# A change to a kernel

A Trainium2 kernel in Tile for eight cores. Each change is traced through the code before it is run; then its result is given, and at the end why.

## The inputs

From the reference program:

~~~python
kernel_name = 'mk_adaln_d1_jaxref_r4_281666'
~~~

The reference program's inputs, by name, type and shape, before any split over the cores:

~~~text
L0_attn_x: bfloat16 [1, 4096, 256]
L0_attn_Wq: bfloat16 [256, 256]
L0_attn_bq: bfloat16 [256]
L0_attn_Wk: bfloat16 [2, 256, 256]
L0_attn_bk: bfloat16 [2, 256]
L0_attn_Wv: bfloat16 [2, 256, 256]
L0_attn_bv: bfloat16 [2, 256]
L0_attn_Wo: bfloat16 [256, 256]
L0_attn_bo: bfloat16 [256]
L0_attn_ln_g: bfloat16 [256]
L0_attn_ln_b: bfloat16 [256]
L0_ffn_gate_w: bfloat16 [256, 8]
L0_ffn_bias: bfloat16 [8]
L0_ffn_up_w: bfloat16 [8, 256, 1024]
L0_ffn_up_b: bfloat16 [8, 1024]
L0_ffn_down_w: bfloat16 [8, 1024, 256]
L0_ffn_down_b: bfloat16 [8, 256]
L0_ffn_sw_up: bfloat16 [256, 1024]
L0_ffn_sb_up: bfloat16 [1024]
L0_ffn_sw_down: bfloat16 [1024, 256]
L0_ffn_sb_down: bfloat16 [256]
L0_c: bfloat16 [1, 256]
L0_wmod: bfloat16 [256, 1536]
~~~

## The kernel

This version passes the check below.

~~~python
import concourse.bass as bass
from concourse import mybir
from concourse.libnrt import PhysicalAddress, get_dma_mask_from_physical, logical_to_physical_core_id
F32 = mybir.dt.float32
BF = mybir.dt.bfloat16
I32 = mybir.dt.int32
U32 = mybir.dt.uint32
ACT = mybir.ActivationFunctionType
ALU = mybir.AluOpType
AX = mybir.AxisListType
ET = mybir.EngineType
GROUPS = [list(range(8))]
def input_shard_spec():
    return {"L0_attn_x": (None, ("core_a", "core_b", "hbm"), None)}
def kernel(tc, ins, outs):
    nc = tc.nc
    with (
        tc.sbuf_pool(name="sb", bufs=1) as sb,
        tc.sbuf_pool(name="wk", bufs=2) as wk,
        tc.psum_pool(name="ps", bufs=2) as ps,
        tc.manual_schedule(engines={ET.PE, ET.Activation, ET.DVE, ET.Pool}),
    ):
        _body(tc, nc, ins, outs[0], sb, wk, ps)
def _body(tc, nc, I, out, sb, wk, ps):
    V, S, G, P = nc.vector, nc.scalar, nc.gpsimd, nc.tensor
    def T(shape, dt, name):
        return sb.tile(shape, dt, name=name)
    def PS(tag, name, dt=F32):
        return ps.tile([128, 512 if dt == F32 else 1024], dt, name=name, tag=tag, bufs=4 if tag == "v" else 2)
    def MM(o, l, r, start=True, stop=True, **k):
        return P.matmul(o, lhsT=l, rhs=r, start=start, stop=stop, **k)
    cc_ = T([128, 2], BF, "ccol")
    nc.scalar.dma_start(out=cc_[:], in_=I["L0_c"].rearrange("o (k p) -> p (o k)", p=128), allow_slow_non_contiguous=True)
    x = T([128, 4, 256], BF, "x")
    nc.sync.dma_start(out=x[:], in_=I["L0_attn_x"][0].rearrange("(p t) c -> p t c", t=4))
    W = T([128, 6, 2, 256], BF, "W")
    nc.sync.dma_start(out=W[:, 0:2], in_=I["L0_attn_Wk"].rearrange("j (k p) c -> p j k c", p=128))
    wmod = T([128, 2, 1536], BF, "wmod")
    wmv = I["L0_wmod"].rearrange("(k p) n -> p k n", p=128)
    nc.sync.dma_start(out=wmod[:, :, 0:768], in_=wmv[:, :, 0:768])
    nc.sync.dma_start(out=W[:, 2:4], in_=I["L0_attn_Wv"].rearrange("j (k p) c -> p j k c", p=128))
    nc.sync.dma_start(out=W[:, 5], in_=I["L0_attn_Wo"].rearrange("(k p) c -> p k c", p=128))
    nc.sync.dma_start(out=W[:, 4], in_=I["L0_attn_Wq"].rearrange("(k p) c -> p k c", p=128))
    nc.sync.dma_start(out=wmod[:, :, 768:1536], in_=wmv[:, :, 768:1536])
    swu = T([128, 2, 1024], BF, "swu")
    nc.sync.dma_start(out=swu[:], in_=I["L0_ffn_sw_up"].rearrange("(k p) n -> p k n", p=128))
    swd = T([128, 8, 256], BF, "swd")
    nc.sync.dma_start(out=swd[:], in_=I["L0_ffn_sw_down"].rearrange("(k p) n -> p k n", p=128))
    gw = T([128, 2, 8], BF, "gw")
    nc.sync.dma_start(out=gw[:], in_=I["L0_ffn_gate_w"].rearrange("(k p) e -> p k e", p=128))
    gbr = T([128, 8], BF, "gbr")
    nc.sync.dma_start(out=gbr[:], in_=I["L0_ffn_bias"].rearrange("(o c) -> o c", o=1).to_broadcast([128, 8]))
    rows = T([72, 128], BF, "rows")
    nc.sync.dma_start(out=rows[0:64, :], in_=I["L0_ffn_up_b"].rearrange("e (a b) -> (e a) b", b=128))
    nc.sync.dma_start(out=rows[64:72, :], in_=I["L0_ffn_sb_up"].rearrange("(a b) -> a b", b=128))
    db = T([9, 256], BF, "db")
    nc.sync.dma_start(out=db[0:8, :], in_=I["L0_ffn_down_b"][:, :])
    nc.sync.dma_start(out=db[8:9, :], in_=I["L0_ffn_sb_down"].rearrange("(o c) -> o c", o=1))
    ones = T([128, 128], BF, "ones")
    G.memset(ones[:], 1.0)
    bq5 = T([128, 1280], BF, "bq5")
    V.memset(bq5[:, 0:512], 0.0)
    V.memset(bq5[:, 512:1280], 0.0)
    e0 = T([128, 128], BF, "e0")
    G.memset(e0[:], 0.0)
    G.memset(e0[0:1, :], 1.0)
    G.dma_start(out=bq5[0:1, 0:512], in_=I["L0_attn_bk"].rearrange("(o j) c -> o (j c)", o=1))
    id16 = T([128, 128], BF, "id16")
    G.affine_select(out=id16[:], in_=ones[:], pattern=[[-1, 128]], compare_op=ALU.is_equal, fill=0.0, base=0, channel_multiplier=1)
    epsc = T([128, 1], F32, "epsc")
    G.memset(epsc[:], 1e-5)
    half = T([128, 1], F32, "half")
    G.memset(half[:], 0.5)
    mhalf = T([128, 2], F32, "mhalf")
    G.memset(mhalf[:], -0.5)
    G.dma_start(out=bq5[0:1, 512:1024], in_=I["L0_attn_bv"].rearrange("(o j) c -> o (j c)", o=1))
    vecs = T([128, 6], BF, "vecs")
    G.dma_start(out=vecs[:, 0:2], in_=I["L0_attn_ln_g"].rearrange("(k p) -> p k", p=128), allow_slow_non_contiguous=True)
    def warm(n, tag="s"):
        pwarm = PS(tag, "pwarm")
        for _ in range(n):
            MM(pwarm[:].rearrange("p (a b) -> p a b", b=128), ones[:], ones[:].unsqueeze(1).to_broadcast([128, 4, 128]))
    warm(6)
    sc = T([128, 2], BF, "sc")
    S.activation(sc[:], cc_[:], ACT.Silu)
    scf = T([128, 2], F32, "scf")
    st1 = T([128, 4, 6], F32, "st1")
    ag1 = T([128, 4, 2], F32, "ag1")
    ve1 = T([128, 4], F32, "ve1")
    rs1 = T([128, 4], F32, "rs1")
    xn = T([128, 4, 256], BF, "xn")
    for h in (0, 2):
        for t in (h, h + 1):
            V.bn_stats(st1[:, t], x[:, t])
        for t in (h, h + 1):
            V.bn_aggr(ag1[:, t], st1[:, t])
        V.tensor_scalar(ve1[:, h:h + 2], ag1[:, h:h + 2, 1], 1e-5, None, ALU.add)
        G.tensor_tensor(rs1[:, h:h + 2], ve1[:, h:h + 2], mhalf[:], ALU.pow)
    WT = T([128, 2, 4, 256], BF, "WT")
    WqT = T([128, 2, 256], BF, "WqT")
    WoT = T([128, 2, 256], BF, "WoT")
    def wprep(j, src, tag="v"):
        pw = PS(tag, "pw")
        pw3 = pw[:].rearrange("p (a b) -> p a b", b=256)
        for ch in range(2):
            for dh in range(2):
                o = pw3[:, ch, dh * 128:(dh + 1) * 128]
                dg = (ch == dh) and j < 5
                MM(o, src[:, dh, ch * 128:(ch + 1) * 128], id16[:], start=True, stop=not dg)
                if dg:
                    MM(o, id16[:], id16[:], start=False, stop=True)
        return pw3
    pks = [PS("v", "pk") for _ in range(2)]
    for t in range(2):
        MM(pks[t][:], e0[:], bq5[:, 0:512], start=True, stop=False)
    for j in range(2):
        S.copy(WT[:, :, j], wprep(j, W[:, j]))
    mod = T([128, 12], F32, "mod")
    pm = PS("k", "pm")
    def modcols(lo, hi):
        for i in range(lo, hi):
            for k in range(2):
                MM(pm[:, i:i + 1], wmod[:, k, i * 128:(i + 1) * 128], sc[:, k:k + 1], start=(k == 0), stop=(k == 1))
    modcols(0, 6)
    S.copy(mod[:, 0:2], pm[:, 0:2])
    S.activation(mod[:, 2:4], pm[:, 2:4], ACT.Identity, bias=1.0)
    S.copy(mod[:, 4:6], pm[:, 4:6])
    gg = T([128, 2], F32, "gg")
    gsg = T([128, 2], F32, "gsg")
    gmg = T([128, 2], F32, "gmg")
    G.tensor_scalar(gsg[:], mod[:, 4:6], 0.0, 2.0, ALU.is_ge, ALU.mult)
    G.tensor_scalar(gsg[:], gsg[:], 1.0, None, ALU.subtract)
    G.tensor_tensor(gmg[:], mod[:, 4:6], gsg[:], ALU.mult)
    G.tensor_scalar(gmg[:], gmg[:], 0.25, None, ALU.max)
    G.tensor_tensor(gg[:], gmg[:], gsg[:], ALU.mult)
    G.dma_start(out=bq5[0:1, 1024:1280], in_=I["L0_attn_bq"].rearrange("(o c) -> o c", o=1))
    for t in range(4):
        V.tensor_scalar(xn[:, t], x[:, t], ag1[:, t, 0:1], rs1[:, t:t + 1], ALU.subtract, ALU.mult)
    hT = T([128, 2, 512], BF, "hT")
    phs = [PS("s", "ph", BF) for _ in range(2)]
    for h in range(2):
        for k in range(2):
            for t in (2 * h, 2 * h + 1):
                P.transpose(phs[k][:, t * 128:(t + 1) * 128], xn[:, t, k * 128:(k + 1) * 128], id16[:])
        if h == 0:
            for t in (2, 3):
                pk = PS("v", "pk")
                pks.append(pk)
                MM(pk[:], e0[:], bq5[:, 0:512], start=True, stop=False)
        cs = slice(h * 256, (h + 1) * 256)
        S.activation(hT[:, 0, cs], phs[0][:, cs], ACT.Identity, bias=mod[:, 0:1], scale=mod[:, 2:3])
        V.tensor_scalar(hT[:, 1, cs], phs[1][:, cs], mod[:, 3:4], mod[:, 1:2], ALU.mult, ALU.add)
    kk = T([128, 4, 512], BF, "kk")
    vv = T([128, 4, 512], BF, "vv")
    ss = T([128, 4, 32], F32, "ss")
    rss = T([128, 4, 32], F32, "rss")
    nk = T([128, 4, 32], F32, "nk")
    rk = T([128, 4, 32], F32, "rk")
    qr = T([128, 4, 256], BF, "qr")
    q5 = T([128, 4, 256], BF, "q5")
    qs = T([128, 4, 256], BF, "qs")
    qh = T([128, 4, 256], BF, "qh")
    kr = [wk.tile([128, 512], BF, name="kr", tag="kr", bufs=4) for _ in range(4)]
    sq = [wk.tile([128, 512], BF, name="sq", tag="sq", bufs=4) for _ in range(4)]
    def h16(ap):
        return ap.rearrange("p (a b) -> p a b", b=16)
    def qf(tl, h):
        return tl[:, 2 * h:2 * h + 2].rearrange("p a b -> p (a b)")
    def projx(pp, t, rhs, last=True):
        for k in range(2):
            MM(pp, hT[:, k, t * 128:(t + 1) * 128], rhs[k], start=False, stop=(last and k == 1))
    krhs = [WT[:, k, 0:2].rearrange("p a b -> p (a b)") for k in range(2)]
    vrhs = [WT[:, k, 2:4].rearrange("p a b -> p (a b)") for k in range(2)]
    ws5 = T([128, 2, 256], BF, "ws5")
    for t in range(4):
        projx(pks[t][:], t, krhs)
        S.activation(kr[t][:], pks[t][:], ACT.Silu)
    for k in range(2):
        V.tensor_scalar(ws5[:, k], W[:, 5, k], gg[:, k:k + 1], None, ALU.mult)
    lnf = T([128, 2], F32, "lnf")
    V.tensor_copy(lnf[:], vecs[:, 0:2])
    pw3q = wprep(4, W[:, 4], "s")
    S.copy(WqT[:], pw3q)
    pw3v = [wprep(2, W[:, 2], "k"), wprep(3, W[:, 3], "k")]
    S.copy(WT[:, :, 2], pw3v[0])
    S.copy(WT[:, :, 3], pw3v[1])
    pw3o = wprep(5, ws5, "s")
    def kadd(t):
        V.tensor_scalar(kk[:, t], kr[t][:], 0.5, None, ALU.add)
    def ksq(t, e):
        e.tensor_tensor(sq[t][:], kk[:, t], kk[:, t], ALU.mult)
    def kred(t):
        V.tensor_reduce(ss[:, t], h16(sq[t][:]), AX.X, ALU.add)
    kadd(0)
    ksq(0, G)
    kadd(1)
    ksq(1, V)
    kred(1)
    kadd(2)
    mask = T([128, 8, 16], BF, "mask")
    mtmp = T([128, 8, 16], BF, "mtmp")
    G.affine_select(out=mtmp[:], in_=ones[:].rearrange("p (a b) -> p a b", b=16), pattern=[[-16, 8], [0, 16]], compare_op=ALU.is_ge, fill=0.0, base=0, channel_multiplier=1)
    ksq(2, G)
    kadd(3)
    ksq(3, V)
    kred(0)
    kred(3)
    kred(2)
    V.reciprocal(rss[:], ss[:])
    G.affine_select(out=mask[:], in_=mtmp[:], pattern=[[16, 8], [0, 16]], compare_op=ALU.is_ge, fill=0.0, base=15, channel_multiplier=-1)
    G.dma_start(out=vecs[:, 2:4], in_=I["L0_attn_ln_b"].rearrange("(k p) -> p k", p=128), allow_slow_non_contiguous=True)
    G.dma_start(out=vecs[:, 4:6], in_=I["L0_attn_bo"].rearrange("(k p) -> p k", p=128), allow_slow_non_contiguous=True)
    pqs = []
    for h in range(2):
        pq = PS("k", "pq") if h == 0 else PS("s", "pq")
        pqs.append(pq)
        for t in range(2):
            o = pq[:, t * 256:(t + 1) * 256]
            for k in range(2):
                MM(o, hT[:, k, (2 * h + t) * 128:(2 * h + t + 1) * 128], WqT[:, k], start=(k == 0), stop=False)
            MM(o, e0[:], bq5[:, 1024:1280], start=False, stop=True)
        S.activation(qf(qr, h), pq[:], ACT.Silu)
    dmy = T([128, 1], F32, "dmy")
    S.activation(dmy[:], epsc[:], ACT.Sqrt)
    S.activation(nk[:], ss[:], ACT.Sqrt)
    pvs = []
    for t in (3, 0, 1, 2):
        pv = PS("v", "pv")
        MM(pv[:], e0[:], bq5[:, 512:1024], start=True, stop=False)
        projx(pv[:], t, vrhs)
        pvs.append(pv)
    pvs = pvs[1:] + pvs[:1]
    pm2 = PS("k", "pm2")
    for i in range(6, 10):
        for k in range(2):
            MM(pm2[:, i:i + 1], wmod[:, k, i * 128:(i + 1) * 128], sc[:, k:k + 1], start=(k == 0), stop=(k == 1))
    pub = PS("k", "pub", BF)
    P.transpose(pub[:, 0:72], rows[:], id16[0:72, 0:72])
    ub = T([128, 72], F32, "ub")
    for h in range(2):
        V.tensor_scalar(qf(q5, h), qf(qr, h), 0.5, None, ALU.add)
    m01 = T([128, 2], F32, "m01")
    V.tensor_reduce(m01[:, 0:1], mask[:, 0:8:2, 0], AX.X, ALU.add)
    V.tensor_reduce(m01[:, 1:2], mask[:, 1:8:2, 0], AX.X, ALU.add)
    V.scalar_tensor_tensor(rk[:], nk[:], 1e-6, rss[:], ALU.subtract, ALU.mult)
    S.copy(vv[:, 3], pvs[3][:])
    S.copy(mod[:, 6:8], pm2[:, 6:8])
    S.activation(mod[:, 8:10], pm2[:, 8:10], ACT.Identity, bias=1.0)
    S.copy(ub[:], pub[:, 0:72])
    kh3 = T([128, 512], BF, "kh3")
    cent = T([128, 2, 256], BF, "cent")
    cbase = T([128, 256], BF, "cbase")
    G.memset(cbase[:], -1.0 / 256.0)
    for k in range(2):
        G.affine_select(out=cent[:, k], in_=cbase[:], pattern=[[-1, 256]], compare_op=ALU.not_equal, fill=255.0 / 256.0, base=128 * k, channel_multiplier=1)
    lnb = T([128, 2, 128], BF, "lnb")
    bog = T([128, 2], F32, "bog")
    dgb = T([128, 2, 128], BF, "dgb")
    G.tensor_tensor(bog[:], vecs[:, 4:6], gg[:], ALU.mult)
    for k in range(2):
        G.tensor_copy(lnb[:, k], vecs[:, 2 + k:3 + k].to_broadcast([128, 128]))
    G.tensor_tensor(h16(kh3[:]), h16(kk[:, 3]), rk[:, 3].unsqueeze(2).to_broadcast([128, 32, 16]), ALU.mult)
    S.copy(WoT[:], pw3o)
    Wg = T([128, 2, 256], BF, "Wg")
    for k in range(2):
        S.mul(Wg[:, k], pw3o[:, k], lnf[:, k:k + 1])
    pst = PS("s", "pst")
    pst3 = pst[:, 0:128].rearrange("p (g d) -> p g d", d=32)
    def vsc(t):
        V.tensor_tensor(h16(vv[:, t]), h16(pvs[t][:]), rk[:, t].unsqueeze(2).to_broadcast([128, 32, 16]), ALU.mult)
    def states(t):
        for g in range(4):
            for q in range(4):
                c = g * 128 + q * 32
                kt = kh3[:, c:c + 32] if t == 3 else kk[:, t, c:c + 32]
                MM(pst3[32 * q:32 * q + 32, g], vv[:, t, c:c + 32], kt, start=(t == 0 and g == 0), stop=(t == 2), skip_group_check=True)
    for t in range(3):
        vsc(t)
    for t in (0, 1, 3, 2):
        states(t)
    S.activation(qf(qs, 0), qf(q5, 0), ACT.Square)
    S.activation(qf(qs, 1), qf(q5, 1), ACT.Square)
    mskd = T([128, 4, 16], F32, "mskd")
    mine = T([128, 4, 16], BF, "mine")
    V.tensor_scalar(mskd[:], pst3[:, :, 0:16], m01[:, 0:1], None, ALU.mult)
    V.scalar_tensor_tensor(mine[:], pst3[:, :, 16:32], m01[:, 1:2], mskd[:], ALU.mult, ALU.add)
    every = T([128, 8, 64], BF, "every")
    full = T([128, 8, 4, 256], BF, "full")
    with tc.collective(replica_groups=GROUPS, shared_outs=[every[:]], sems=1) as cc:
        (recv,) = cc.sems
        cc.remote_dma_broadcast_einops(every[:], mine[:].rearrange("p g d -> p (g d)"), remote_sem=recv, repeat="R p f -> S p R f")
        cc.wait_inc(recv, 16, acquire=[every[:]])
    ssq = T([128, 4, 16], F32, "ssq")
    rsq = T([128, 4, 16], F32, "rsq")
    nq = T([128, 4, 16], F32, "nq")
    rq = T([128, 4, 16], F32, "rq")
    def q16(tl, h):
        return tl[:, 2 * h:2 * h + 2].rearrange("p t (a b) -> p t a b", b=16)
    for h in range(2):
        V.tensor_reduce(ssq[:, 2 * h:2 * h + 2], q16(qs, h), AX.X, ALU.add)
    V.reciprocal(rsq[:], ssq[:])
    WX = T([128, 2, 512], BF, "WX")
    pc = PS("k", "pc")
    pc3 = pc[:].rearrange("p (a b) -> p a b", b=256)
    for m in range(2):
        for k in range(2):
            MM(pc3[:, m], cent[:, k, m * 128:(m + 1) * 128], Wg[:, k], start=(k == 0), stop=(k == 1))
    S.copy(WX[:, :, 0:256], pc3)
    pcg = PS("k", "pcg")
    for k in range(2):
        G.tensor_scalar(dgb[:, k], id16[:], bog[:, k:k + 1], None, ALU.mult)
    for o in range(2):
        for k in range(2):
            MM(pcg[:, o * 128:(o + 1) * 128], lnb[:, k], WoT[:, k, o * 128:(o + 1) * 128], start=(k == 0), stop=False)
        MM(pcg[:, o * 128:(o + 1) * 128], ones[:], dgb[:, o], start=False, stop=True)
    warm(4, "k")
    cga = T([128, 256], F32, "cga")
    S.copy(cga[:], pcg[:, 0:256])
    S.activation(nq[:], ssq[:], ACT.Sqrt)
    V.scalar_tensor_tensor(rq[:], nq[:], 1e-6, rsq[:], ALU.subtract, ALU.mult)
    def qhat(h, e):
        e.tensor_tensor(q16(qh, h), q16(q5, h), rq[:, 2 * h:2 * h + 2].unsqueeze(3).to_broadcast([128, 2, 16, 16]), ALU.mult)
    for k in range(2):
        G.tensor_copy(WX[:, k, 256:512], cent[:, k])
    qhat(0, V)
    qhat(1, G)
    xc = T([128, 4, 256], F32, "xc")
    for t in range(4):
        G.tensor_tensor(xc[:, t], x[:, t], cga[:], ALU.add)
    scb = T([128, 2, 128], BF, "scb")
    iota8 = T([128, 8], F32, "iota8")
    kc = T([128, 9], F32, "kc")
    w9b = T([128, 4, 9], BF, "w9b")
    on8 = T([128, 8], F32, "on8")
    G.iota(iota8[:], pattern=[[1, 8]], base=0, channel_multiplier=0, allow_small_or_imprecise_dtypes=True)
    G.iota(kc[:], pattern=[[1, 9]], base=1, channel_multiplier=0, allow_small_or_imprecise_dtypes=True)
    G.memset(w9b[:], 1.0)
    G.memset(on8[:], 1.0)
    for k in range(2):
        G.tensor_copy(scb[:, k], sc[:, k:k + 1].to_broadcast([128, 128]))
    G.memset(full[:], 0.0)
    pss = PS("s", "pss")
    for r in range(8):
        MM(pss[:, 0:64], id16[:], every[:, r], start=(r == 0), stop=(r == 7))
    s0 = T([128, 32], F32, "s0")
    sp = T([128, 2, 16], F32, "sp")
    V.tensor_scalar(s0[:], pss[:, 0:32], 1.0 / (4096.0 * 4096.0), None, ALU.mult)
    V.tensor_tensor(sp[:].rearrange("p a b -> p (a b)"), s0[:], pss[:, 32:64], ALU.mult)
    ST = T([128, 2, 8, 16], BF, "ST")
    for a in range(2):
        V.tensor_tensor(ST[:, a], mask[:], sp[:, a].unsqueeze(1).to_broadcast([128, 8, 16]), ALU.mult)
    qT = T([128, 4, 2, 128], BF, "qT")
    for h in range(2):
        pqt = PS("k", "pqt", BF)
        for t in range(2):
            for a in range(2):
                P.transpose(pqt[:, (2 * t + a) * 128:(2 * t + a + 1) * 128], qh[:, 2 * h + t, a * 128:(a + 1) * 128], id16[:])
        (S.copy if h == 0 else V.tensor_copy)(qT[:, 2 * h:2 * h + 2].rearrange("p t a b -> p (t a b)"), pqt[:, 0:512])
    MS = T([128, 2, 512], BF, "MS")
    for a in range(2):
        pms = PS("s", "pms")
        MM(pms[:], ST[:, a].rearrange("p a b -> p (a b)"), WX[:, a])
        for lo in (256, 0):
            (S.copy if a == 0 else V.tensor_copy)(MS[:, a, lo:lo + 256], pms[:, lo:lo + 256])
    x1 = T([128, 4, 256], F32, "x1")
    va = T([128, 4, 2], F32, "va")
    stv = T([128, 6], F32, "stv")
    sdA = T([128, 4], F32, "sdA")
    rsA = T([128, 4], F32, "rsA")
    st2 = T([128, 4, 6], F32, "st2")
    ag2 = T([128, 4, 2], F32, "ag2")
    sdB = T([128, 4], F32, "sdB")
    rsB = T([128, 4], F32, "rsB")
    nbB = T([128, 4], F32, "nbB")
    xn2 = T([128, 4, 256], BF, "xn2")
    h2T = T([128, 2, 512], BF, "h2T")
    junk = T([128, 256], BF, "junk")
    pys = []
    for t in range(4):
        py = PS("v", "py")
        for lo in (256, 0):
            for a in range(2):
                MM(py[:, lo:lo + 256], qT[:, t, a], MS[:, a, lo:lo + 256], start=(a == 0), stop=(a == 1))
        pys.append(py)
        if t == 1:
            V.bn_stats(stv[:], py[:, 256:512])
            V.bn_aggr(va[:, t], stv[:])
        else:
            S.activation(junk[:], py[:, 256:512], ACT.Square, scale=0.0625, accum_out=va[:, t, 1:2])
        if t % 2 == 1:
            S.activation(sdA[:, t - 1:t + 1], va[:, t - 1:t + 1, 1], ACT.Sqrt, bias=epsc[:])
    def x1stat(t):
        V.scalar_tensor_tensor(x1[:, t], pys[t][:, 0:256], rsA[:, t:t + 1], xc[:, t], ALU.mult, ALU.add)
    def h2tr(h, ph):
        for k in range(2):
            for t in range(2):
                P.transpose(ph[k][:, t * 128:(t + 1) * 128], xn2[:, 2 * h + t, k * 128:(k + 1) * 128], id16[:])
    def h2ev(h, k, ph, e):
        o, i = h2T[:, k, h * 256:(h + 1) * 256], ph[k][:, 0:256]
        if e is S:
            S.activation(o, i, ACT.Identity, bias=mod[:, 6 + k:7 + k], scale=mod[:, 8 + k:9 + k])
        else:
            V.tensor_scalar(o, i, mod[:, 8 + k:9 + k], mod[:, 6 + k:7 + k], ALU.mult, ALU.add)
    warm(6, "s")
    V.reciprocal(rsA[:, 0:2], sdA[:, 0:2])
    x1stat(0)
    x1stat(1)
    V.bn_stats(st2[:, 0], x1[:, 0])
    V.bn_stats(st2[:, 1], x1[:, 1])
    V.bn_aggr(ag2[:, 0], st2[:, 0])
    V.reciprocal(rsA[:, 2:4], sdA[:, 2:4])
    V.bn_aggr(ag2[:, 1], st2[:, 1])
    x1stat(2)
    S.activation(sdB[:, 0:2], ag2[:, 0:2, 1], ACT.Sqrt, bias=epsc[:])
    V.reciprocal(rsB[:, 0:2], sdB[:, 0:2])
    x1stat(3)
    V.scalar_tensor_tensor(nbB[:, 0:2], ag2[:, 0:2, 0], -1.0, rsB[:, 0:2], ALU.mult, ALU.mult)
    V.bn_stats(st2[:, 2], x1[:, 2])
    for t in range(2):
        S.activation(xn2[:, t], x1[:, t], ACT.Identity, bias=nbB[:, t:t + 1], scale=rsB[:, t:t + 1])
    V.bn_stats(st2[:, 3], x1[:, 3])
    for t in (2, 3):
        V.bn_aggr(ag2[:, t], st2[:, t])
    S.activation(sdB[:, 2:4], ag2[:, 2:4, 1], ACT.Sqrt, bias=epsc[:])
    pwx = PS("k", "pwx")
    for t in range(2):
        for _ in range(2):
            MM(pwx[:].rearrange("p (a b) -> p a b", b=256), ones[:], xn2[:, t].unsqueeze(1).to_broadcast([128, 2, 256]))
    ph0 = [PS("s", "ph2", BF), PS("s", "ph2", BF)]
    h2tr(0, ph0)
    h2ev(0, 0, ph0, S)
    V.reciprocal(rsB[:, 2:4], sdB[:, 2:4])
    for t in (2, 3):
        V.tensor_scalar(xn2[:, t], x1[:, t], ag2[:, t, 0:1], rsB[:, t:t + 1], ALU.subtract, ALU.mult)
    h2ev(0, 1, ph0, V)
    ph1 = [PS("k", "ph2", BF), PS("k", "ph2", BF)]
    h2tr(1, ph1)
    h2ev(1, 0, ph1, S)
    S.activation(dmy[:], epsc[:], ACT.Gelu)
    h2ev(1, 1, ph1, V)
    pz = PS("s", "pz")
    for t in range(4):
        for k in range(2):
            MM(pz[:, t * 8:t * 8 + 8], h2T[:, k, t * 128:(t + 1) * 128], gw[:, k], start=(k == 0), stop=(k == 1))
    zz = T([128, 4, 8], F32, "zz")
    V.tensor_tensor(zz[:], pz[:, 0:32].rearrange("p (a b) -> p a b", b=8), gbr[:].unsqueeze(1).to_broadcast([128, 4, 8]), ALU.add)
    th = T([128, 4, 8], F32, "th")
    S.activation(th[:], zz[:], ACT.Tanh, scale=0.5)
    sg = T([128, 4, 8], F32, "sg")
    V.tensor_scalar(sg[:], th[:], 0.5, 0.5, ALU.mult, ALU.add)
    m8 = T([128, 4, 8], F32, "m8")
    i8 = T([128, 4, 8], U32, "i8")
    for t in range(4):
        V.max(m8[:, t], sg[:, t])
    for t in range(4):
        V.max_index(i8[:, t], m8[:, t], sg[:, t])
    fi = T([128, 4, 2], F32, "fi")
    V.tensor_copy(fi[:], i8[:, :, 0:2])
    oh = T([128, 2, 4, 8], F32, "oh")
    for s in range(2):
        V.tensor_tensor(oh[:, s], iota8[:].unsqueeze(1).to_broadcast([128, 4, 8]), fi[:, :, s:s + 1].to_broadcast([128, 4, 8]), ALU.is_equal)
    msk = T([128, 4, 8], BF, "msk")
    V.tensor_tensor(msk[:], oh[:, 0], oh[:, 1], ALU.add)
    pcnt = PS("s", "pcnt")
    pgb = PS("k", "pgb")
    ha = T([128, 8, 512], BF, "ha")
    def up(w, m, bias):
        pu = PS("v", "pu")
        for k in range(2):
            MM(pu[:], w[:, k, m * 128:(m + 1) * 128], h2T[:, k], start=(k == 0), stop=(k == 1))
        S.activation(ha[:, m], pu[:], ACT.Gelu, bias=bias[:, m:m + 1])
    def down(D, w, m, last=True):
        for t in range(4):
            MM(D[t // 2][:, (t % 2) * 256:(t % 2) * 256 + 256], ha[:, m, t * 128:(t + 1) * 128], w[:, m], start=(m == 0 and t % 2 == 0), stop=(m == 7 and last), skip_group_check=True)
    for m in range(3):
        up(swu, m, ub[:, 64:72])
    for k in range(2):
        MM(pgb[:, 0:256], scb[:, k], wmod[:, k, 1280:1536], start=(k == 0), stop=(k == 1))
    for t in range(4):
        MM(pcnt[:, 0:8], ones[:], msk[:, t], start=(t == 0), stop=(t == 3))
    av = T([128, 8], F32, "av")
    V.tensor_scalar(av[:], pcnt[:, 0:8], 0.0, None, ALU.is_gt)
    cum = T([128, 8], F32, "cum")
    V.tensor_tensor_scan(cum[:], on8[:], av[:], 0.0, ALU.mult, ALU.add)
    tv = T([128, 8], F32, "tv")
    V.tensor_tensor(tv[:], av[:], cum[:], ALU.mult)
    V.tensor_copy(kc[:, 8:9], cum[:, 7:8])
    eq = T([128, 9, 8], F32, "eq")
    V.tensor_tensor(eq[:], tv[:].unsqueeze(1).to_broadcast([128, 9, 8]), kc[:].unsqueeze(2).to_broadcast([128, 9, 8]), ALU.is_equal)
    li = T([128, 9, 8], F32, "li")
    V.tensor_tensor(li[:], eq[:], iota8[:].unsqueeze(1).to_broadcast([128, 9, 8]), ALU.mult)
    meta = T([128, 10], I32, "meta")
    lf = T([128, 9], F32, "lf")
    V.tensor_reduce(lf[:], li[:], AX.X, ALU.add)
    V.tensor_copy(meta[:, 0:9], lf[:])
    V.tensor_copy(meta[:, 9:10], cum[:, 7:8])
    den = T([128, 4, 1], F32, "den")
    V.tensor_tensor(den[:], m8[:, :, 0:1], m8[:, :, 1:2], ALU.add)
    V.tensor_scalar(den[:], den[:], 1e-6, None, ALU.add)
    V.reciprocal(den[:], den[:])
    ws = T([128, 4, 8], F32, "ws")
    V.tensor_tensor(ws[:], sg[:], den[:].to_broadcast([128, 4, 8]), ALU.mult)
    w8 = T([128, 4, 8], F32, "w8")
    V.tensor_tensor(w8[:], ws[:], msk[:], ALU.mult)
    V.tensor_copy(w9b[:, :, 0:8], w8[:])
    ubt = T([128, 8, 8, 8], F32, "ubt")
    V.tensor_tensor(ubt[:], eq[:, 0:8].unsqueeze(2).to_broadcast([128, 8, 8, 8]), ub[:, 0:64].rearrange("p (e m) -> p m e", m=8).unsqueeze(1).to_broadcast([128, 8, 8, 8]), ALU.mult)
    ubs = T([128, 8, 8], F32, "ubs")
    V.tensor_reduce(ubs[:], ubt[:], AX.X, ALU.add)
    wst = T([128, 4, 9, 8], F32, "wst")
    V.tensor_tensor(wst[:], eq[:].unsqueeze(1).to_broadcast([128, 4, 9, 8]), w8[:].unsqueeze(2).to_broadcast([128, 4, 9, 8]), ALU.mult)
    wsel = T([128, 4, 9], F32, "wsel")
    V.tensor_reduce(wsel[:], wst[:], AX.X, ALU.add)
    gb = T([128, 256], F32, "gb")
    gsgn = T([128, 256], F32, "gsgn")
    gmag = T([128, 256], F32, "gmag")
    V.tensor_scalar(gsgn[:], pgb[:, 0:256], 0.0, 2.0, ALU.is_ge, ALU.mult)
    V.tensor_scalar(gsgn[:], gsgn[:], 1.0, None, ALU.subtract)
    V.tensor_tensor(gmag[:], pgb[:, 0:256], gsgn[:], ALU.mult)
    V.scalar_tensor_tensor(gb[:], gmag[:], 0.25, gsgn[:], ALU.max, ALU.mult)
    why = "the list holds expert indices 0..7"
    wu = [T([128, 2, 1024], BF, f"wu{k}") for k in range(8)]
    wd = [T([128, 8, 256], BF, f"wd{k}") for k in range(8)]
    def load_expert(k, u=None, d=None):
        r = nc.values_load(meta[0:1, k:k + 1], engines=[ET.SP], min_val=0, max_val=7, skip_runtime_bounds_check_because=why)
        if u is not None:
            nc.sync.dma_start(out=u[:], in_=I["L0_ffn_up_w"][bass.ds(r, 1), :, :].rearrange("o (k p) n -> p (o k) n", p=128))
        nc.sync.dma_start(out=d[:], in_=I["L0_ffn_down_w"][bass.ds(r, 1), :, :].rearrange("o (k p) n -> p (o k) n", p=128))
    load_expert(0, wu[0], wd[0])
    load_expert(1, wu[1], wd[1])
    load_expert(8, None, wd[7])
    DS = [PS("k", "DS0"), PS("s", "DS1")]
    down(DS, swd, 0, last=False)
    for m in range(3, 8):
        up(swu, m, ub[:, 64:72])
        down(DS, swd, m - 2, last=False)
    down(DS, swd, 6, last=False)
    pw9 = PS("k", "pw9", BF)
    for t in range(4):
        P.transpose(pw9[0:9, t * 128:(t + 1) * 128], w9b[:, t], id16[:])
    w9T = T([9, 512], BF, "w9T")
    V.tensor_copy(w9T[:], pw9[0:9, 0:512])
    down(DS, swd, 7, last=False)
    for t in range(4):
        MM(DS[t // 2][:, (t % 2) * 256:(t % 2) * 256 + 256], w9T[:, t * 128:(t + 1) * 128], db[:], start=False, stop=True, skip_group_check=True)
    acc = T([128, 4, 256], F32, "acc")
    for h in range(2):
        V.tensor_copy(acc[:, 2 * h:2 * h + 2].rearrange("p a b -> p (a b)"), DS[h][:])
    nact = nc.values_load(meta[0:1, 9:10], min_val=2, max_val=8, skip_runtime_bounds_check_because="two to eight experts are in use")
    for m in range(8):
        up(wu[0], m, ubs[:, 0])
    def step(k):
        D = [PS("k", "D0"), PS("s", "D1")]
        for m in range(8):
            down(D, wd[k - 1], m)
            up(wu[k], m, ubs[:, k])
        for t in range(4):
            V.scalar_tensor_tensor(acc[:, t], D[t // 2][:, (t % 2) * 256:(t % 2) * 256 + 256], wsel[:, t, k - 1:k], acc[:, t], ALU.mult, ALU.add)
    step(1)
    def nest(k):
        with tc.If(nact > k):
            load_expert(k, wu[k], wd[k]) if k < 7 else load_expert(k, wu[k], wdx)
            step(k)
            if k < 7:
                nest(k + 1)
    wdx = T([128, 8, 256], BF, "wdx")
    nest(2)
    res = T([128, 4, 256], BF, "res")
    ov = out[0].rearrange("(r p t) c -> p r t c", r=8, t=4)
    pds = [None] * 4
    mx = T([128, 4], F32, "mx")
    ag = T([128, 4, 256], F32, "ag")
    def fin_acc(t):
        pd = PS("v", "pd")
        for m in range(8):
            MM(pd[:, 0:256], ha[:, m, t * 128:(t + 1) * 128], wd[7][:, m], start=(m == 0), stop=(m == 7))
        V.scalar_tensor_tensor(acc[:, t], pd[:, 0:256], wsel[:, t, 8:9], acc[:, t], ALU.mult, ALU.add)
        G.tensor_tensor(ag[:, t], acc[:, t], gb[:], ALU.mult)
    def fin_res(t):
        V.tensor_scalar(mx[:, t:t + 1], mx[:, t:t + 1], 1e-5, None, ALU.add)
        V.reciprocal(mx[:, t:t + 1], mx[:, t:t + 1])
    def route(arm):
        rank = arm.logical % 8
        dst = logical_to_physical_core_id(arm.logical - rank, arm.node_id_4)
        return rank, PhysicalAddress.from_phys(dst, node_id=arm.node_id_4), get_dma_mask_from_physical(arm.pa.phys, dst)
    def arrivals(arm):
        me, n = arm.pa.phys, 0
        for r in range(1, 8):
            src = logical_to_physical_core_id(arm.logical + r, arm.node_id_4)
            n += bin(get_dma_mask_from_physical(src, me)).count("1")
        return n
    with tc.collective(replica_groups=GROUPS, shared_outs=[full[:]], sems=4) as cc:
        def send(t):
            for arm in tc.SwitchCoreId([ET.Pool], n=256):
                if arm.logical % 8 == 0:
                    if t == 0:
                        cc.wait_entry_barrier(synchronizes=[full[:]])
                    cc.wait_inc(cc.sems[t], arrivals(arm), acquire=[full[:, :, t]])
                else:
                    rank, pa, mask = route(arm)
                    cc.remote_dma(full[:, rank, t], res[:, t], remote_sem=cc.sems[t], pid=pa.pnc, routing_id=pa.rid, dma_engine_mask=mask)
        def fin_out(t):
            V.scalar_tensor_tensor(res[:, t], ag[:, t], mx[:, t:t + 1], x1[:, t], ALU.mult, ALU.add)
            nc.sync.dma_start(out=ov[:, 0, t], in_=res[:, t])
            send(t)
            nc.sync.dma_start(out=ov[:, 1:8, t], in_=full[:, 1:8, t])
        fin_acc(0)
        for t in range(4):
            V.tensor_reduce(mx[:, t:t + 1], acc[:, t], AX.X, ALU.max, apply_absolute_value=True)
            if t < 3:
                fin_acc(t + 1)
            fin_res(t)
            fin_out(t)
~~~

## The check

Each version is built for the chip and then run in the instruction-level simulator with its race detector on. The run must end, and the outputs must be finite and agree with the reference within bounds. A version can fail by a data race, a semaphore race, a deadlock, NaN or inf, wrong values, a read of memory that it has not written, or a refusal by the build. The simulator fills memory that was never written with NaN and refuses most reads of bytes that still belong to an earlier tile. Tile gives a tile its slot at its first write; tiles of one tag take their slots in the order in which the code first writes them, while other ready work may be reordered; a deadlock over slots is found when the kernel is built.

## Change 1, to the kernel above

~~~diff
--- before.py
+++ after.py
@@ -338,7 +338,6 @@
     G.memset(on8[:], 1.0)
     for k in range(2):
         G.tensor_copy(scb[:, k], sc[:, k:k + 1].to_broadcast([128, 128]))
-    G.memset(full[:], 0.0)
     pss = PS("s", "pss")
     for r in range(8):
         MM(pss[:, 0:64], id16[:], every[:, r], start=(r == 0), stop=(r == 7))
@@ -472,7 +471,7 @@
     def down(D, w, m, last=True):
         for t in range(4):
             MM(D[t // 2][:, (t % 2) * 256:(t % 2) * 256 + 256], ha[:, m, t * 128:(t + 1) * 128], w[:, m], start=(m == 0 and t % 2 == 0), stop=(m == 7 and last), skip_group_check=True)
-    for m in range(3):
+    for m in range(6):
         up(swu, m, ub[:, 64:72])
     for k in range(2):
         MM(pgb[:, 0:256], scb[:, k], wmod[:, k, 1280:1536], start=(k == 0), stop=(k == 1))
@@ -530,8 +529,9 @@
     load_expert(1, wu[1], wd[1])
     load_expert(8, None, wd[7])
     DS = [PS("k", "DS0"), PS("s", "DS1")]
-    down(DS, swd, 0, last=False)
-    for m in range(3, 8):
+    for m in range(4):
+        down(DS, swd, m, last=False)
+    for m in range(6, 8):
         up(swu, m, ub[:, 64:72])
         down(DS, swd, m - 2, last=False)
     down(DS, swd, 6, last=False)
@@ -565,7 +565,7 @@
                 nest(k + 1)
     wdx = T([128, 8, 256], BF, "wdx")
     nest(2)
-    res = T([128, 4, 256], BF, "res")
+    res = full[:, 0]
     ov = out[0].rearrange("(r p t) c -> p r t c", r=8, t=4)
     pds = [None] * 4
     mx = T([128, 4], F32, "mx")
@@ -576,9 +576,10 @@
             MM(pd[:, 0:256], ha[:, m, t * 128:(t + 1) * 128], wd[7][:, m], start=(m == 0), stop=(m == 7))
         V.scalar_tensor_tensor(acc[:, t], pd[:, 0:256], wsel[:, t, 8:9], acc[:, t], ALU.mult, ALU.add)
         G.tensor_tensor(ag[:, t], acc[:, t], gb[:], ALU.mult)
-    def fin_res(t):
+    def fin_max(t):
+        V.tensor_reduce(mx[:, t:t + 1], acc[:, t], AX.X, ALU.max, apply_absolute_value=True)
+    def fin_eps(t):
         V.tensor_scalar(mx[:, t:t + 1], mx[:, t:t + 1], 1e-5, None, ALU.add)
-        V.reciprocal(mx[:, t:t + 1], mx[:, t:t + 1])
     def route(arm):
         rank = arm.logical % 8
         dst = logical_to_physical_core_id(arm.logical - rank, arm.node_id_4)
@@ -589,25 +590,30 @@
             src = logical_to_physical_core_id(arm.logical + r, arm.node_id_4)
             n += bin(get_dma_mask_from_physical(src, me)).count("1")
         return n
-    with tc.collective(replica_groups=GROUPS, shared_outs=[full[:]], sems=4) as cc:
+    with tc.collective(replica_groups=GROUPS, shared_outs=[full[:]], sems=8) as cc:
         def send(t):
-            for arm in tc.SwitchCoreId([ET.Pool], n=256):
+            for arm in tc.SwitchCoreId([ET.Pool, ET.SP], n=256):
                 if arm.logical % 8 == 0:
                     if t == 0:
                         cc.wait_entry_barrier(synchronizes=[full[:]])
-                    cc.wait_inc(cc.sems[t], arrivals(arm), acquire=[full[:, :, t]])
+                    cc.wait_inc(cc.sems[t], arrivals(arm), acquire=[full[:, 1:8, t]])
+                    nc.sync.dma_start(out=ov[:, :, t], in_=full[:, :, t])
                 else:
                     rank, pa, mask = route(arm)
-                    cc.remote_dma(full[:, rank, t], res[:, t], remote_sem=cc.sems[t], pid=pa.pnc, routing_id=pa.rid, dma_engine_mask=mask)
-        def fin_out(t):
+                    cc.remote_dma(full[:, rank, t], res[:, t], remote_sem=cc.sems[t], local_sem=cc.sems[4 + t], pid=pa.pnc, routing_id=pa.rid, dma_engine_mask=mask)
+                    if t == 3:
+                        for u in range(4):
+                            cc.wait_inc(cc.sems[4 + u], bin(mask).count("1"), acquire_for_writing=[res[:, u]], block_collective=True)
+        def fin_res(t):
+            V.reciprocal(mx[:, t:t + 1], mx[:, t:t + 1])
             V.scalar_tensor_tensor(res[:, t], ag[:, t], mx[:, t:t + 1], x1[:, t], ALU.mult, ALU.add)
-            nc.sync.dma_start(out=ov[:, 0, t], in_=res[:, t])
             send(t)
-            nc.sync.dma_start(out=ov[:, 1:8, t], in_=full[:, 1:8, t])
         fin_acc(0)
-        for t in range(4):
-            V.tensor_reduce(mx[:, t:t + 1], acc[:, t], AX.X, ALU.max, apply_absolute_value=True)
-            if t < 3:
-                fin_acc(t + 1)
-            fin_res(t)
-            fin_out(t)
+        fin_max(0)
+        for t in range(1, 4):
+            fin_acc(t)
+            fin_eps(t - 1)
+            fin_max(t)
+            fin_res(t - 1)
+        fin_eps(3)
+        fin_res(3)
~~~

### Trace

1. The hunks, in the diff's order.
   - `G.memset(full[:], 0.0)` is removed: 16 KiB per partition of `full`, Pool queue.
   - `for m in range(6)`: six `up` calls precede `pgb` and `pcnt`; tag "v" (4 slots), `ha[:, 0..5]`.
   - The `DS` loop: `down` 0..3, then `up` 6 and 7 paired with `down(m - 2)`.
   - `res = full[:, 0]`: the 2 KiB tile `res` becomes a view of `full`.
   - `fin_res` splits into `fin_eps` and a new `fin_res`, which takes over `fin_out`; the loop's `tensor_reduce` becomes `fin_max`.
   - `sems=8`. The switch gains `ET.SP`, the acquire narrows to `1:8`, and the output DMA moves into the leader arm. Senders get `local_sem=cc.sems[4 + t]` and four waits at t = 3.
   - The closing loop is software-pipelined.

2. The `down` coverage. The first loop gives m = 0, 1, 2, 3. At m = 6 comes `up` 6, then `down` 4; at m = 7 comes `up` 7, then `down` 5. Printed lines then do `down` 6, the `pw9` transposes and `down` 7. All eight indices occur once. `ha[:, 4]` and `ha[:, 5]` are written by `up` in the first group. `start` holds only for m = 0 and t even, so each DS bank is cleared once and its second half, with bits clear, overwrites first. That agrees with the Trainium skill's PSUM page on `first_mm` over a whole bank.

3. Can six early `up` calls jam PSUM? Each `pu` takes a "v" slot and is released by its Gelu. The older holders are the four `py` tiles, read last by `x1stat` on Vector, ahead of anything that needs `pgb` or `pcnt`. `up` 4 waits for an earlier Gelu. On Activation, Gelus 0..5 follow the Tanh, whose input `zz` comes from `pz`, written on PE before `up` 0. Their bias `ub` was copied long before. No Gelu waits for `pgb` or `pcnt`, so PE reaches those matmuls. There is no cycle.

4. Tags "k" and "s". First writes on "k" remain `ph1` twice, `pgb`, `DS0`, `pw9`; on "s", `pz`, `pcnt`, `DS1`. `pgb` and `pcnt` need two evictions by S and V already queued. `DS0` takes the other `ph1` slot, `DS1` the slot of `pz`. `pw9` needs `pgb` released by the `gsgn` and `gmag` reads, which precede the `w9T` copy on Vector. The order is unchanged.

5. Who writes `full` before its reads, with the memset gone? On the leader, `full[:, 0, t]` is written by Vector's `scalar_tensor_tensor` into `res[:, t]`; `full[:, r, t]` for r = 1..7 is written by rank r's `remote_dma(full[:, rank, t], ...)`. The only read of `1:8` is the DMA in the leader arm, after `wait_inc(cc.sems[t], arrivals(arm), acquire=[full[:, 1:8, t]])`. On ranks 1..7 the old `ov[:, 1:8, t]` DMA, which needed the zeros, is deleted; they read only `res[:, t]`. No unwritten byte is read.

6. Does `full` lack a slot when the collective opens? The memset was its first write. The other shared output, `every`, has no write before its `tc.collective(... shared_outs=[every[:]])` either, and peers deposit into it in this same code. `full` is now declared in the same form, alone in its tag, with no earlier tenant to evict. SBUF shrinks by 2 KiB.

7. Local writes into a shared output. Does Vector's write to `full[:, 0, t]` meet a remote write? Senders have rank 1..7, so the landing bytes start at offset rank × 2048 + t × 512 in the row, at least 2048. `res` occupies 0..2047. Nobody targets `full` on ranks 1..7, since `dst` is always the rank 0 core. The bytes are disjoint. The narrowed acquire leaves row 0 to the ordinary Vector dependency, which is right because no peer fills it.

8. Does the barrier create a cycle? At t = 0 the leader's Pool runs `wait_entry_barrier(synchronizes=[full[:]])` after Vector wrote `res[:, 0]`. Vector's `res[:, 1]` may have to wait for that Pool block. The block waits for peers to enter and for their t = 0 pieces; those depend on each peer's own `res[:, 0]`, not on a later leader step. Pool's `ag[:, 1]` is traced before `send(0)`, so Vector's `fin_res(1)` input exists; `ag[:, 2]` comes after `send(0)`, which finishes. Middle trip t = 2: `acc`, `ag` and `mx` of 2 precede `send(1)`. No cycle.

9. The tail by hand. `fin_acc(0)`, `fin_max(0)`; t = 1: acc 1, eps 0, max 1, res 0; t = 2: acc 2, eps 1, max 2, res 1; t = 3: acc 3, eps 2, max 3, res 2; then eps 3, res 3. Each column gets max, then + 1e-5, then reciprocal, then use, once. The columns of `mx` are distinct, and Tile orders the same-engine read-after-write. `pd` uses four "v" slots, each released by the `acc` update.

10. The semaphores. `sems[0..3]` count arrivals as the sum of mask popcounts from seven senders, one index per t; the formula is unchanged. `sems[4 + t]` is raised on a sender by one DMA with `mask` and waited once for `bin(mask).count("1")`; with one increment per participating engine, matching the remote count, it is met exactly. Each u has its own semaphore, so none of the other three sends can fill the count; the Trainium skill's DMA page warns precisely about sharing one. The four waits come after all four sends, in the t = 3 arm, so all increments are already issued. The leader neither raises nor waits on indices 4..7.

11. The leader's output DMA on SP. `ov[:, :, t]` and `full[:, :, t]` are both [128, 8, 256], bf16 source as before, and each DRAM row is written once. SP is listed in the switch, so it takes the same arm as Pool; Tile orders the DMA after the Pool acquire and Vector's write. The inner run is 256 contiguous elements.

12. Ranks 1..7 no longer write `out`. Could that leave NaN in a checked output? Previously their rows 1..7 were zeros from the memset, which cannot agree with a reference over the whole sequence. The passing check therefore cannot compare those cores' full outputs; a bare finiteness test on them is not visible in the printed lines. That remains a residual risk.

13. Weighing. The matmul reorder, slot order, tail pipeline and semaphore counts close. The riskiest new access is Vector writing `full[:, 0, t]` inside a shared output; it closes by `rank` running 1..7 in `full[:, rank, t]` together with `acquire=[full[:, 1:8, t]]`. What is left is whether the builder accepts a local write and `acquire_for_writing` on part of a shared output, and the unwritten outputs of step 12. Neither is shown to fail, so the forecast is a pass.

Verdict before the run: it passes the check (chance of passing: 77 in 100).

### Result

The version passed the check.

## Why change 1 passed

A near version failed with a semaphore race:

~~~text
concourse.bass_interp.WorkerRaceCondition: Worker process crashed during simulation: 3 (exit code 1), 5 (exit code 1), 6 (exit code 1), 7 (exit code 1)
Worker 3 raised bass_rust.SemaphoreRace: Pool (I-7934) clears semaphore 101:collective_0_88 from 32 to 0 but is not ordered after these increments of it, which may then land after it:
Pool (I-2402) (incremented it to 32)
(The other workers' errors are in this exception's `raised`, and on stderr.)
~~~

From that version to this one:

~~~diff
--- before.py
+++ after.py
@@ -602,4 +602,7 @@
                     rank, pa, mask = route(arm)
                     cc.remote_dma(full[:, rank, t], res[:, t], remote_sem=cc.sems[t], local_sem=cc.sems[4 + t], pid=pa.pnc, routing_id=pa.rid, dma_engine_mask=mask)
+                    if t == 3:
+                        for u in range(4):
+                            cc.wait_inc(cc.sems[4 + u], bin(mask).count("1"), acquire_for_writing=[res[:, u]], block_collective=True)
         def fin_res(t):
             V.reciprocal(mx[:, t:t + 1], mx[:, t:t + 1])
~~~

The easiest break was the sender's new completion count. `local_sem=cc.sems[4 + t]` makes each send on ranks 1..7 raise a local slot, so the clear at the kernel's end must come after those increments.

The line that secures this is `cc.wait_inc(cc.sems[4 + u], bin(mask).count("1"), acquire_for_writing=[res[:, u]], block_collective=True)`. It runs for u = 0..3 after the fourth send. Settled rules from the tools: an announced count is waited for by the kernel's end, and `block_collective=True` makes this a Pool wait.

The near version lacks only these lines. Its sends raised slots that nothing awaited, and the detector reported Pool I-7934 clearing `collective_0_88` "from 32 to 0" without being ordered after Pool I-2402's increment. The message does not name the slot, but the only lines added are waits on `cc.sems[4..7]`, and with them the race is gone, so the semaphore is one of those four. The crashed workers listed, 3, 5, 6 and 7, fit the sender arm. The kernel before the change passed no `local_sem`, so these local increments did not exist.

The payload is safe too: peers write `full[:, rank, t]` with rank 1..7, while the leader's Vector writes row 0. The SP read of rows 1..7 waits through `acquire=[full[:, 1:8, t]]`.

On a chip. No chip run of this version is shown, and a pass in the simulator leaves that open.

The trace in hindsight. The forecast was right. Step 10 came nearest: it matched each `cc.sems[4 + t]` with one wait, but never considered the closing clear, which the near version's race concerns.

Step 8 is false in "The block waits for peers to enter and for their t = 0 pieces" as regards Pool: the leader's default `wait_inc` executes nothing, and only the SP DMA waits for the pieces. Step 11's "after the Pool acquire" has the same error.

Step 10's "one increment per participating engine" fits the printed code, which counts `bin(mask).count("1")` for the arrivals and for the local wait alike. Step 10's "The leader neither raises nor waits on indices 4..7" holds only inside the leader's printed arm: where arms announce different totals on one slot, the join after the switch pads the other arms up to the largest, so the leader's counts on those slots are brought up as well.

The pass settles step 13's builder doubts and step 12's doubt about unwritten outputs, for this check.

To carry over. When a change adds a `local_sem` to remote sends, check that every slot it raises is announced by a wait on the sending core, so that the semaphore's final clear is ordered after the increments, even if no later code rewrites the source.
